# Gated state-space mixer with squeeze-excite gate and quantized residual convolutions

A Trainium2 kernel in raw Bass, and a series of changes to it. Each change is traced through the code, then its result is given.

The batch of eight images is held as 128 partitions (two halves of 64 channels) by four images of 256 tokens, and each engine runs one straight-line instruction stream. The tensor engine computes projections, chunked state-space products, transposes and nine-tap convolutions into the eight banks of `ps`, whose banks are reused under many names. The scalar engine applies activations and evacuates banks, the vector engine does statistics, scans, gating and rounding, and the GPSIMD engine takes part of the elementwise work. Named semaphores, raised when the producing instruction completes, order the hand-overs between engines and the reuse of a bank that another engine has read. At the end the first convolution runs in the three groups of `IMAGES`, the second takes images 0 and 1 together and then images 2 and 3 one by one, and the sync engine stores `o_sb` in three pieces.

## The inputs

The reference program's inputs, by name, type and shape:

~~~text
x: float32 [8, 64, 16, 16]
L0_conv_in_proj_w: float32 [324, 64]
L0_conv_conv_w: float32 [128, 4]
L0_conv_conv_b: float32 [128]
L0_conv_dt_bias: float32 [4]
L0_conv_A_log: float32 [4]
L0_conv_D: float32 [4]
L0_conv_norm_w: float32 [64]
L0_conv_out_proj_w: float32 [64, 128]
L0_conv_se_w1: float32 [16, 64]
L0_conv_se_b1: float32 [16]
L0_conv_se_w2: float32 [64, 16]
L0_conv_se_b2: float32 [64]
L1_conv_bn1_g: float32 [64]
L1_conv_bn1_b: float32 [64]
L1_conv_bn1_m: float32 [64]
L1_conv_bn1_v: float32 [64]
L1_conv_conv1_w: float32 [64, 64, 3, 3]
L1_conv_bn2_g: float32 [64]
L1_conv_bn2_b: float32 [64]
L1_conv_bn2_m: float32 [64]
L1_conv_bn2_v: float32 [64]
L1_conv_conv2_w: float32 [64, 64, 3, 3]
L1_conv_threshold: float32 [1]
~~~

## The kernel

This version passes the check below. Parts that the changes do not touch are left out, as marked.

~~~python
from contextlib import ExitStack
import numpy as np
import concourse.bass as bass
from concourse import mybir
ALU = mybir.AluOpType
ACT = mybir.ActivationFunctionType
AX = mybir.AxisListType
F32 = mybir.dt.float32
BF16 = mybir.dt.bfloat16
P = 128
BATCH, CH, SIDE = 8, 64, 16
TOK = SIDE * SIDE
HALF_B = BATCH // 2
COLS = HALF_B * TOK
BANK = 512
HEADS, HDIM, NST, TAPS = 4, 16, 32, 4
CHUNK = 64
TILES = BATCH * TOK // P
IH = TILES * HEADS
PSIDE = SIDE + 2
W33 = 9 * CH
PARTS = 3
GRP = 16
GROUPS = IH // GRP
SELK = 2 * PARTS * GRP
EPS = 1e-5
MAGIC = 1.5 * 2.0 ** 23
LEVELS = 255.0
_z = (1 + np.cos(np.pi * (np.arange(64) + 0.5) / 64)) / 18
_s = np.sqrt(_z)
SERIES = [float(c) for c in np.polyfit(_z, np.arctanh(_s) / _s, 6)]
V_CWX, V_CBX = 0, 4
V_CWB, V_CBB = 5, 9
V_CWC, V_CBC = 10, 14
V_D, V_NW = 15, 16
# ... lines 36 to 38 left out
V_TH = 27
V_DTB, V_ALOG = 28, 32
V_PAIR = 36
V_N = 36 + P
K_ID, K_HALF, K_ROW, K_ES, K_EM, K_DELTA, K_SEL = 0, 128, 256, 320, 448, 480, 544
K_N = 576
A_XS, A_B, A_C, A_DT, A_Z = 0, 128, 384, 640, 648
A_N = 776
B_Z0, B_X0, B_O1, B_O2, B_F1, B_F2 = 0, 128, 256, 384, 512, 544
B_N = 672
def build(nc, x, wa, wb, vec, cst, c1n, c1t, c2t, out):
    with ExitStack() as ctx:
        def sb(name, shape, dt=F32):
            return ctx.enter_context(nc.sbuf_tensor(name, shape, dt))
        def sem(name):
            return ctx.enter_context(nc.semaphore(name))
# ... lines 55 to 138 left out
        xtap0 = qb[:, 0:2, :]
        qc = sb("qc", [P, HALF_B, TOK])
        x0_sb = qc[:, :, :].rearrange("p b t -> p (b t)")
        h1 = sb("h1", [P, HALF_B, PSIDE, PSIDE], BF16)
        h2 = sb("h2", [P, HALF_B, PSIDE, PSIDE], BF16)
        o_sb = sb("o_sb", [P, HALF_B, TOK])
        preload = sb("preload", [P, 1])
        wk1 = sb("wk1", [P, 9, 2, CH], BF16)
        wk2 = sb("wk2", [P, 9, 2, CH], BF16)
        wst = sb("wst", [P, 4, 6])
        wmv = sb("wmv", [P, 2, 2])
        aw = sb("aw", [P, 2])
        mxr = sb("mxr", [1, 1])
        sc = sb("sc", [P, 64])
        bnp = sb("bnp", [P, 8])
        ps = ctx.enter_context(nc.psum_tensor("ps", [P, 8, BANK], F32))
        XS, BB, CB, DTB, ZB, STAT, WARM = (0, 1), 2, 3, 4, (5, 6), 7, 6
        SPREAD, XTB = (2, 3), (0, 1)
        GB, BTB = (5, 6), 7
        Z0B, X0B = (5, 7), (6, 4)
        SB, YA, YI, OUT_T, SSQ, PO = (2, 3), (0, 1), (5, 6), (5, 6), (2, 3), (4, 7)
        SE, C1, C2 = (0, 1), (7, 2, 3), (5, 6, 2)
        IMAGES = (slice(1, 2), slice(0, 1), slice(2, 4))
        ld_x0, ld_x1, ld_wa, ld_vec, ld_cst, ld_wb = (sem(n) for n in ("ld_x0", "ld_x1", "ld_wa", "ld_vec", "ld_cst", "ld_wb"))
        ld_w1n, ld_w1t, ld_w2t = (sem(n) for n in ("ld_w1n", "ld_w1t", "ld_w2t"))
        st_out = sem("st_out")
        dve_step, pool_step = sem("dve_step"), sem("pool_step")
        zero_bf, zero_dam, zero_m_dve, zero_mm, zero_xdz, zero_h, zero_c, zero_conv, zero_wk = (
            sem(n) for n in ("zero_bf", "zero_dam", "zero_m_dve", "zero_mm", "zero_xdz", "zero_h", "zero_c", "zero_conv", "zero_wk"))
        sel_ready, delta_ready = sem("sel_ready"), sem("delta_ready")
        mv_ready, msq_ready, gm_ready, var_ready, rstd_ready, nbias_ready, u_dve, u_act = (
            sem(n) for n in ("mv_ready", "msq_ready", "gm_ready", "var_ready", "rstd_ready", "nbias_ready", "u_dve", "u_act"))
        xs_proj, b_proj, c_proj, dt_proj, z_proj, z0_proj, x0_proj = (
            sem(n) for n in ("xs_proj", "b_proj", "c_proj", "dt_proj", "z_proj", "z0_proj", "x0_proj"))
        x_tap0, x_tap1, x_two_taps, x_conv0, x_conv1, b_tap, c_tap, b_conv, c_conv, x_silu, b_silu, c_silu = (
# ... lines 174 to 188 left out
        s4_ready, f1_ready, f1_sb, f2_ready, sg_ready, x1_ready = (
            sem(n) for n in ("s4_ready", "f1_ready", "f1_sb", "f2_ready", "sg_ready", "x1_ready"))
        relu1, h1_ready, conv1, relu2, h2_ready, conv2, o_done = (
            sem(n) for n in ("relu1", "h1_ready", "conv1", "relu2", "h2_ready", "conv2", "o_done"))
        clipped = sem("clipped")
        a4_ready, aw_ready, w_mm, w_dve, w_act = (sem(n) for n in ("a4_ready", "aw_ready", "w_mm", "w_dve", "w_act"))
# ... lines 195 to 198 left out
        def tile(j, b, k, h=0):
            return 8 * j + 4 * b + 2 * k + h
        def wide(ap, n):
            return ap.unsqueeze(2).broadcast_to([ap.shape[0], ap.shape[1], n])
        @block.sync
        def _(sp):
            sp.dma_start(x_sb[:, 0:2, :], x[:, 0:2, :]).then_inc(ld_x0, 16)
            sp.dma_start(vc[:, :], vec).then_inc(ld_vec, 16)
            sp.dma_start(wa_sb[:, :], wa).then_inc(ld_wa, 16)
            sp.dma_start(w2t[:, :], c2t).then_inc(ld_w2t, 16)
            sp.dma_start(w1t[:, :], c1t).then_inc(ld_w1t, 16)
            for m, bs in enumerate((slice(0, 2), slice(2, 3), slice(3, 4))):
                sp.wait_ge(o_done, m + 1)
                sp.dma_start(out[:, bs, :], o_sb[:, bs, :]).then_inc(st_out, 16)
            sp.wait_ge(st_out, 48)
        @block.tensor
        def _(pe):
            mul = nc.tensor.matmul
            def pair_stats(bank, col, turn):
                o = ps[:, bank, col:col + 2 * HALF_B].rearrange("p (b e) -> p b e", e=2)
                pe.wait_ge(mv_ready, turn)
                mul(o, pair, mv[:, :, :], start=True, stop=False)
                pe.wait_ge(msq_ready, turn)
                mul(o[:, :, 1], pair, msq[:, :], start=False, stop=True).then_inc(gm_ready, 1)
            def keep_warm(count, bank=WARM):
                for _ in range(count):
                    mul(ps[:, bank, :], zbf[:, 0:P], zbf[:, :], start=True, stop=True)
            pe.wait_ge(zero_bf, 1)
            keep_warm(10)
# ... lines 228 to 230 left out
            pe.wait_ge(ld_wa, 16)
            for j in range(2):
                for b in range(2):
                    if b == 0:
                        pe.wait_ge(u_dve, j + 1)
                    else:
                        pe.wait_ge(u_act, j + 1)
                    for k in range(2):
                        col = HEADS * tile(j, b, k)
                        last = mul(ps[:, DTB, col:col + 8], u[:, 2 * j + b, P * k:P * k + P], wa_sb[:, A_DT:A_DT + 8],
                                   start=True, stop=True)
            last.then_inc(dt_proj, 1)
            pe.wait_ge(var_ready, 1)
            pe.wait_ge(aw_ready, 1)
            pe.wait_ge(ld_cst, 16)
            nc.tensor.transpose(ps[0:1, STAT, 8:8 + CH], aw[0:CH, 1:2], ident[0:CH, 0:CH])
            mul(ps[:, STAT, 0:1], pair, aw[:, 0:1], start=True, stop=True).then_inc(w_mm, 1)
            for m in range(2):
                mul(ps[:, XS[m], :], wa_sb[:, A_XS:A_XS + P], u[:, 2 * m:2 * m + 2, :], start=True, stop=True).then_inc(xs_proj, 1)
            pe.wait_ge(w_dve, 1)
            mul(ps[0:CH, STAT, 80:81], one_row, mxr[:, :], start=True, stop=True)
            mul(ps[CH:P, STAT, 80:81], one_row, mxr[:, :], start=True, stop=True).then_inc(w_mm, 1)
            for bank, col, done in ((BB, A_B, b_proj), (CB, A_C, c_proj)):
                for q in range(4):
                    j = q % 2
                    at = col + P * j + 32 * q
                    last = mul(ps[32 * q:32 * q + 32, bank, :], wa_sb[:, at:at + 32], u[:, 2 * j:2 * j + 2, :],
                               start=True, stop=True)
                last.then_inc(done, 1)
            pe.wait_ge(w_dve, 2)
            mul(ps[:, STAT, 96:99], half_ones, sc[:, 8:11], start=True, stop=True).then_inc(w_mm, 1)
            keep_warm(4)
            for m in range(2):
                mul(ps[:, ZB[m], :], wa_sb[:, A_Z:A_Z + P], u[:, 2 * m:2 * m + 2, :], start=True, stop=True).then_inc(z_proj, 1)
            pe.wait_ge(dt_arg, 1)
            pe.wait_ge(da_ready, 2)
            mul(ps[:, DTB, 256:320], dam[:, :], cs[:, K_DELTA:K_DELTA + CHUNK], start=True, stop=True)
            pe.wait_ge(parts_ready, 2)
            pe.wait_ge(sel_ready, 2)
            for g in range(GROUPS):
                last = mul(ps[0:SELK, DTB, CHUNK * g:CHUNK * g + CHUNK],
                           damp[:, g, :, :, :].rearrange("p c a e -> p (c a e)"), rsel[:, :], start=True, stop=True)
            last.then_inc(row_ready, 1)
            def spread_rows(g):
                if g >= 2:
                    pe.wait_ge(scanned, g - 1)
                j, i4 = divmod(g, 4)
                o = ps[:, SPREAD[g % 2], :].rearrange("p (b h t) -> p b h t", b=2, t=CHUNK)
                for head in range(HEADS):
                    last = mul(o[:, :, head, :], sel[:, HEADS * i4 + head, :], rows3[:, 2 * j:2 * j + 2, :], start=True, stop=True)
                last.then_inc(spread, 1)
            def inner_products(b, c):
                k, c2 = divmod(c, 2)
                return mul(ps[64 * c2:64 * c2 + 64, GB[b], 256 * k:256 * k + 256], bc[:, b, CHUNK * c:CHUNK * c + CHUNK],
                           cblk[:, b, c, :, :], start=True, stop=True)
            def x_to_tokens(j):
                pe.wait_ge(x_silu, 2 - j)
                for b in range(2):
                    for k in range(2):
                        col = P * (2 * b + k)
                        last = nc.tensor.transpose(ps[:, XTB[j], col:col + P], xc[:, 2 * j + b, P * k:P * k + P], ident)
                last.then_inc(xt_ready, 1)
# ... lines 293 to 295 left out
            def gate_z(m):
                mul(ps[:, Z0B[m], :], wb_sb[:, B_Z0:B_Z0 + P], u[:, 2 * m:2 * m + 2, :], start=True, stop=True).then_inc(z0_proj, 1)
            def gate_x(m):
                mul(ps[:, X0B[m], :], wb_sb[:, B_X0:B_X0 + P], u[:, 2 * m:2 * m + 2, :], start=True, stop=True).then_inc(x0_proj, 1)
            pe.wait_ge(ld_wb, 16)
            pe.wait_ge(silu_z, 1)
# ... lines 302 to 308 left out
            pe.wait_ge(emr_ready, 1)
            mul(ps[:, DTB, 448:480], cs[:, K_ES:K_ES + P], emr[:, :], start=True, stop=True).then_inc(pt_ready, 1)
            spread_rows(2)
            pe.wait_ge(w_dve, 3)
            mul(ps[:, STAT, 112:114], half_ones, sc[:, 16:18], start=True, stop=True).then_inc(w_mm, 1)
            spread_rows(3)
            spread_rows(4)
# ... lines 316 to 320 left out
            def inner_pair(part):
                b, c = divmod(2 * part, 4)
                inner_products(b, c)
                inner_products(b, c + 1).then_inc(g_ready, 1)
# ... lines 325 to 354 left out
            def inside(j, b):
                for k in range(2):
                    for e in range(2):
                        for h in range(2):
                            for pr in range(2):
                                q0 = 64 * h + 32 * pr
                                i, head = tile(j, b, k, h), 2 * pr + e
                                col = P * (2 * b + k)
                                mul(ps[q0:q0 + 32, YA[j], col:col + P], xdz[:, i, head, :, :], mm[:, i, head, :, :],
                                    start=(b, k, e) == (0, 0, 0), stop=False)
            pe.wait_ge(xd_ready, 4)
            pe.wait_ge(m_dve, 1)
# ... lines 367 to 372 left out
            for j in range(2):
                for b in range(2):
                    for c in range(4):
# ... lines 376 to 378 left out
                        if c == 0:
                            last = mul(o, zbf[:, 0:CHUNK], zbf[:, 0:P], start=True, stop=True)
                        else:
                            last = mul(o, csilu[:, b, CHUNK * c:CHUNK * c + CHUNK], hblk[:, c - 1, b, j, :, :], start=True, stop=True)
                last.then_inc(yi_ready, 1)
            def from_states(j):
                pe.wait_ge(yp_ready, j + 1)
                for b in range(2):
                    for k in range(2):
                        col = P * (2 * b + k)
                        i = tile(j, b, k)
                        last = mul(ps[:, YA[j], col:col + P], yp[:, i:i + 2, :].rearrange("p h e -> p (h e)"), ident,
                                   start=False, stop=(b, k) == (1, 1))
                last.then_inc(ya_ready, 1)
            pe.wait_ge(m_dve, 2)
            pe.wait_ge(m_pool, 2)
            inside(0, 1)
            from_states(0)
            pe.wait_ge(m_dve, 3)
            pe.wait_ge(m_pool, 3)
            inside(1, 0)
            pe.wait_ge(m_dve, 4)
            pe.wait_ge(m_pool, 4)
            inside(1, 1)
            pe.wait_ge(h_ready, 1)
            from_states(1)
            def gated_share(m, bs=(0, 1)):
                pe.wait_ge(gated0, m + 1)
                for b in bs:
                    mul(ps[:, PO[m], TOK * b:TOK * b + TOK], wb_sb[:, B_O1:B_O1 + P],
                        g0[:, BANK * m + TOK * b:BANK * m + TOK * b + TOK], start=(b == 0), stop=False)
            pe.wait_ge(norm_w_ready, 1)
            pe.wait_ge(h_ready, 1)
            for j in range(2):
                pe.wait_ge(yp_ready, 2)
                pe.wait_ge(ysq_ready, j + 1)
                for t in range(4):
                    at = slice(BANK * j + P * t, BANK * j + P * t + P)
                    last = mul(ps[:, SSQ[j], 2 * t:2 * t + 2], ysq[:, at], half_ones[:, 0:P:CH], start=True, stop=True)
                last.then_inc(ssq_ready, 1)
                for t in range(4):
                    at = slice(BANK * j + P * t, BANK * j + P * t + P)
                    last = mul(ps[:, OUT_T[j], P * t:P * t + P], yg[:, at], wo2[:, :], start=True, stop=True)
                last.then_inc(out_t, 1)
                if j == 0:
                    gated_share(0)
            def out_sums(j):
                pe.wait_ge(on_ready, j + 1)
                mul(ps[:, SE[j], 16:18], wb_sb[:, B_O1:B_O1 + P], g0s[:, 2 * j:2 * j + 2], start=True, stop=False)
                for b in range(2):
                    for k in range(2):
                        i = tile(j, b, k)
                        last = mul(ps[:, SE[j], 16 + b:17 + b], on[:, i:i + 2, :].rearrange("p h e -> p (h e)"), ones[:, :],
                                   start=False, stop=(b, k) == (1, 1))
                last.then_inc(osum_ready, 1)
            def back(j, *ts):
                for t in ts:
                    i = 8 * j + 2 * t
                    last = mul(ps[:, PO[j], P * t:P * t + P], on[:, i:i + 2, :].rearrange("p h e -> p (h e)"), ident,
                               start=False, stop=(t == 3))
                return last
            pe.wait_ge(yg_ready, 2)
            pe.wait_ge(g0_sum, 1)
            out_sums(0)
            back(0, 0, 1)
            out_sums(1)
            gated_share(1, [0])
            pe.wait_ge(s4_ready, 1)
            mul(ps[0:32, SE[0], 0:4], wb_sb[:, B_F1:B_F1 + 32], s4[:, :], start=True, stop=True).then_inc(f1_ready, 1)
            back(0, 2, 3).then_inc(o_ready, 1)
            pe.wait_ge(f1_sb, 1)
            mul(ps[:, SE[1], 0:4], wb_sb[0:32, B_F2:B_F2 + P], f1[:, :], start=True, stop=True).then_inc(f2_ready, 1)
            gated_share(1, [1])
            back(1, 0, 1, 2, 3).then_inc(o_ready, 1)
            keep_warm(12)
            pair_stats(SE[0], 8, 2)
            keep_warm(15)
            def conv(o, wk, src, bs):
                for tap in range(9):
                    dy, dx = divmod(tap, 3)
                    last = mul(o, wk[:, tap, :, :], src[:, bs, dy:dy + SIDE, dx:dx + SIDE], start=(tap == 0), stop=(tap == 8))
                return last
            pe.wait_ge(wq_ready, 2)
            for turn, bs in enumerate(IMAGES):
                pe.wait_ge(h1_ready, turn + 1)
                conv(ps[:, C1[turn], 0:TOK * (bs.stop - bs.start)], wk1, h1, bs).then_inc(conv1, 1)
            pe.wait_ge(wq_ready, 4)
            pe.wait_ge(h2_ready, 2)
            conv(ps[:, C2[0], :], wk2, h2, slice(0, 2)).then_inc(conv2, 1)
            pe.wait_ge(h2_ready, 3)
            for b in (2, 3):
                conv(ps[:, C2[b - 1], 0:TOK], wk2, h2, slice(b, b + 1)).then_inc(conv2, 1)
        @block.scalar
        def _(act):
            go = nc.scalar.activation
            act.dma_start(x_sb[:, 2:4, :], x[:, 2:4, :]).then_inc(ld_x1, 16)
            act.dma_start(w1n[:, :], c1n).then_inc(ld_w1n, 16)
            act.dma_start(cs[:, :], cst).then_inc(ld_cst, 16)
            act.dma_start(wb_sb[:, :], wb).then_inc(ld_wb, 16)
            act.wait_ge(zero_bf, 1)
            go(cblk[:, :, :, :, :].rearrange("p b c q t -> p (b c) (q t)"),
               zbf[:, 0:4 * CHUNK].unsqueeze(1).broadcast_to([P, 8, 4 * CHUNK]), ACT.Copy).then_inc(zero_c, 1)
# ... lines 481 to 483 left out
            go(aexp[:, :], vc[:, V_ALOG:V_ALOG + HEADS], ACT.Exp).then_inc(a_ready, 1)
            act.wait_ge(nbias_ready, 1)
            for b in (1, 3):
                go(u[:, b, :], x_sb[:, b, :], ACT.Identity, scale=rstd[:, b:b + 1], bias=nbias[:, b:b + 1]).then_inc(u_act, 1)
# ... lines 488 to 504 left out
            for c2 in range(2):
                s = slice(64 * c2, 64 * c2 + 64)
                go(dam[s, IH * c2:IH * c2 + IH], dtp[s, :], ACT.Exp, scale=-1.0).then_inc(da_ready, 1)
            for k in range(1, TAPS - 1):
                go(btap[:, k, :, :], b_src, ACT.Copy, scale=vc[:, V_CWB + k:V_CWB + k + 1]).then_inc(b_tap, 1)
            for m in range(2):
                act.wait_ge(z_proj, m + 1)
                go(sz[:, BANK * m:BANK * m + BANK], ps[:, ZB[m], :], ACT.Silu).then_inc(silu_z, 1)
            for k in range(TAPS - 1):
                go(xtap1[:, k, :, :], ps[:, XS[1], :].rearrange("p (b t) -> p b t", b=2), ACT.Copy,
# ... lines 515 to 525 left out
            act.wait_ge(z0_proj, 1)
            go(sg0[:, 0:BANK], ps[:, Z0B[0], :], ACT.Silu).then_inc(z0_silu, 1)
            def x_silu_of(m, done):
                act.wait_ge(done, 1)
                go(xc[:, 2 * m:2 * m + 2, :], xc[:, 2 * m:2 * m + 2, :], ACT.Silu).then_inc(x_silu, 1)
# ... lines 531 to 534 left out
            def g_out(b):
                act.wait_ge(g_ready, 2 * b + 2)
                o = gsb[:, :, :].rearrange("p (j b k h) t -> p b k h j t", j=2, b=2, k=2)[:, b]
                src = ps[:, GB[b], :].rearrange("p (k h j t) -> p k h j t", k=2, h=2, j=2)
                for k in range(2):
                    go(o[:, k], src[:, k], ACT.Copy).then_inc(g_sb, 1)
# ... lines 541 to 546 left out
            for m in range(2):
                if m == 1:
                    act.wait_ge(z0_proj, 2)
                    go(sg0[:, BANK:COLS], ps[:, Z0B[1], :], ACT.Silu)
                act.wait_ge(x0_proj, m + 1)
                go(x0_sb[:, BANK * m:BANK * m + BANK], ps[:, X0B[m], :], ACT.Copy).then_inc(gate_sb, 1)
            act.wait_ge(h_ready, 1)
            act.wait_ge(zero_h, 1)
            for q in (2, 3):
                s = slice(32 * q, 32 * q + 32)
                go(hblk[s, :, :, q % 2, q // 2, :], hc[s, :, :, :], ACT.Copy).then_inc(hb_act, 1)
            go(preload[:, :], vc[:, V_V1:V_V1 + 1], ACT.Sqrt)
            def signed_weights(c, w, wk):
                act.wait_ge(zero_wk, 2)
                act.wait_ge(w_int, c + 1)
                for h in range(2):
                    s = slice(64 * h, 64 * h + 64)
                    go(wk[s, :, h, :], w[s, :].rearrange("p (a c) -> p a c", c=CH), ACT.Copy, scale=2.0, bias=-LEVELS).then_inc(wq_ready, 1)
            for j in range(2):
                act.wait_ge(yg_ready, j + 1)
                go(ysq[:, BANK * j:BANK * j + BANK], yg[:, BANK * j:BANK * j + BANK], ACT.Square).then_inc(ysq_ready, 1)
            for j in range(2):
                act.wait_ge(ms_ready, j + 1)
                go(sd[:, 8 * j:8 * j + 8], ms[:, 8 * j:8 * j + 8], ACT.Sqrt).then_inc(sd_ready, 1)
            go(preload[:, :], vc[:, V_V1:V_V1 + 1], ACT.Sigmoid)
            act.wait_ge(std_ready, 1)
            for c, (w, ld) in enumerate(((w1t, ld_w1t), (w2t, ld_w2t))):
                act.wait_ge(ld, 16)
                go(w[:, :], w[:, :], ACT.Identity, scale=sc[:, 40 + c:41 + c], bias=sc[:, 44 + c:45 + c]).then_inc(w_norm, 1)
            act.wait_ge(f1_ready, 1)
            go(f1[:, :], ps[0:32, SE[0], 0:4], ACT.Relu, scale=1.0 / TOK, bias=vc[0:32, V_SB1:V_SB1 + 1]).then_inc(f1_sb, 1)
            act.wait_ge(f2_ready, 1)
            go(sg[:, :], ps[:, SE[1], 0:4], ACT.Sigmoid, bias=vc[:, V_SB2:V_SB2 + 1]).then_inc(sg_ready, 1)
            signed_weights(0, w1t, wk1)
            act.wait_ge(a4_ready, 2)
            for b in (0, 2):
                go(qa[:, b, :], x1[:, b, :], ACT.Relu, scale=a4[:, b:b + 1], bias=b4[:, b:b + 1]).then_inc(relu1, 1)
            signed_weights(1, w2t, wk2)
            act.wait_ge(bn_ready, 1)
            for turn, bs in enumerate(IMAGES):
                n_b = bs.stop - bs.start
                act.wait_ge(conv1, turn + 1)
                go(qc[:, bs, :], ps[:, C1[turn], 0:TOK * n_b].rearrange("p (b t) -> p b t", b=n_b), ACT.Relu,
                   scale=bnp[:, 2:3], bias=bnp[:, 3:4]).then_inc(relu2, 1)
        @block.vector
        def _(dve):
            n = [0]
            def seal(ins):
                n[0] += 1
                ins.then_inc(dve_step, 1)
                dve.wait_ge(dve_step, n[0])
            vec_ = nc.vector
            ts, tt, stt = vec_.tensor_scalar, vec_.tensor_tensor, vec_.scalar_tensor_tensor
            def channel_stats(turn):
                for b in range(HALF_B):
                    last = vec_.bn_aggr(mv[:, b, :], st[:, b, :])
                last.then_inc(mv_ready, 1)
                dve.wait_ge(mv_ready, turn)
                tt(msq[:, :], mv[:, :, 0], mv[:, :, 0], ALU.mult).then_inc(msq_ready, 1)
            def group_stats(bank, col, turn):
                g = ps[:, bank, col:col + 2 * HALF_B].rearrange("p (b e) -> p b e", e=2)
                dve.wait_ge(gm_ready, turn)
                seal(vec_.tensor_copy(gmean[:, :], g[:, :, 0]))
                seal(stt(gvar[:, :], gmean[:, :], -1.0, gmean[:, :], ALU.mult, ALU.mult))
                stt(gvar[:, :], g[:, :, 1], EPS, gvar[:, :], ALU.add, ALU.add).then_inc(var_ready, 1)
            def negative_bias(turn):
                dve.wait_ge(rstd_ready, turn)
                stt(nbias[:, :], gmean[:, :], -1.0, rstd[:, :], ALU.mult, ALU.mult).then_inc(nbias_ready, 1)
            vec_.memset(ones[:, :], 1.0)
            seal(vec_.memset(zrow[:, :], 0.0))
            vec_.memset(zbf[:, :], 0.0).then_inc(zero_bf, 1)
            vec_.memset(mm[0:64, 0:TILES // 2, :, 1, :], 0.0).then_inc(zero_m_dve, 1)
            for m, ld in enumerate((ld_x0, ld_x1)):
                dve.wait_ge(ld, 16)
                for b in (2 * m, 2 * m + 1):
                    last = vec_.bn_stats(st[:, b, :], x_sb[:, b, :])
            seal(last)
            channel_stats(1)
            dve.wait_ge(ld_w1n, 16)
            seal(vec_.tensor_reduce(aw[:, 0:1], w1n[:, :], AX.X, ALU.add, apply_absolute_value=True))
            group_stats(STAT, 0, 1)
            vec_.tensor_reduce(aw[:, 1:2], w1n[:, :], AX.X, ALU.max, apply_absolute_value=True).then_inc(aw_ready, 1)
            negative_bias(1)
            dve.wait_ge(nbias_ready, 1)
            for b in (0, 2):
                ts(u[:, b, :], x_sb[:, b, :], rstd[:, b:b + 1], nbias[:, b:b + 1], ALU.mult, ALU.add).then_inc(u_dve, 1)
            dve.wait_ge(ld_w2t, 16)
            for c, w in enumerate((w1n, w2t)):
                for h in range(2):
                    last = vec_.bn_stats(wst[:, 2 * c + h, :], w[:, W33 // 2 * h:W33 // 2 * (h + 1)])
            seal(last)
            for c in range(2):
                last = vec_.bn_aggr(wmv[:, c, :], wst[:, 2 * c:2 * c + 2, :])
            dve.wait_ge(dt_proj, 1)
            dt_b = vc[:, V_DTB:V_DTB + HEADS].unsqueeze(1).broadcast_to([P, TILES, HEADS])
            tt(dtx[:, :].rearrange("p (i h) -> p i h", h=HEADS), ps[:, DTB, 0:IH].rearrange("p (i h) -> p i h", h=HEADS),
# ... lines 643 to 672 left out
            def c_earlier_tap(k):
                d = TAPS - 1 - k
                return stt(cc[:, :, d:], ps[:, CB, :].rearrange("p (b t) -> p b t", b=2)[:, :, 0:TOK - d],
                           vc[:, V_CWC + k:V_CWC + k + 1], cc[:, :, d:], ALU.mult, ALU.add)
            def x_earlier_tap(k):
                d = TAPS - 1 - k
                return stt(xc[:, 0:2, d:], ps[:, XS[0], :].rearrange("p (b t) -> p b t", b=2)[:, :, 0:TOK - d],
                           vc[:, V_CWX + k:V_CWX + k + 1], xc[:, 0:2, d:], ALU.mult, ALU.add)
# ... lines 681 to 717 left out
            def products(g):
                dve.wait_ge(spread, g + 1)
                dst = ell[:, g // 4, g % 4, :, :, :].rearrange("p b h t -> p (b h t)")
                vec_.tensor_tensor_scan(dst, ps[:, SPREAD[g % 2], :], delta[:, :], 0.0, ALU.mult, ALU.add).then_inc(scanned, 1)
            def chunk_decays(j):
                dve.wait_ge(scanned, 4 * j + 4)
                return vec_.tensor_copy(l_end[:, 8 * j:8 * j + 8, :].rearrange("p (b i) h -> p b i h", b=2),
                                        ell[:, j, :, :, :, CHUNK - 1].rearrange("p i b h -> p b i h"))
# ... lines 726 to 740 left out
            def dt_x(j):
                dve.wait_ge(xt_ready, 2 - j)
                src = ps[:, XTB[j], :].rearrange("p (i r e d) -> p i r e d", r=2, e=2, d=HDIM)
                for e in range(2):
                    i8 = slice(8 * j, 8 * j + 8)
                    tt(xdz_v[:, i8, :, e, e, :], src[:, :, :, e, :],
                       dt_v[:, i8, :, e].unsqueeze(3).broadcast_to([P, 8, 2, HDIM]), ALU.mult).then_inc(xd_ready, 1)
# ... lines 748 to 761 left out
            def blocks(j, b):
                i4 = slice(8 * j + 4 * b, 8 * j + 4 * b + 4)
                g = gsb[0:64, i4, :].unsqueeze(2).broadcast_to([64, 4, HEADS, CHUNK])
                tt(mm[0:64, i4, :, 0, :], ell[0:64, j, :, b, :, :], g, ALU.mult).then_inc(m_dve, 1)
# ... lines 766 to 774 left out
            def decay(dst, src, c):
                for b in range(2):
                    last = tt(dst[:, b, :].rearrange("p (h e) -> p h e", e=HDIM), src[:, b, :].rearrange("p (h e) -> p h e", e=HDIM),
                              wide(ebv[:, b, c, :], HDIM), ALU.mult)
                seal(last)
# ... lines 780 to 789 left out
            def decayed(j):
                dve.wait_ge(yi_ready, j + 1)
                tt(yp[:, 8 * j:8 * j + 8, :].rearrange("p i (h e) -> p (i h) e", e=HDIM),
                   ps[:, YI[j], :].rearrange("p (i e) -> p i e", e=HDIM), wide(pt[:, 32 * j:32 * j + 32], HDIM),
                   ALU.mult).then_inc(yp_ready, 1)
            def gated_y(j):
                at = slice(BANK * j, BANK * j + BANK)
                dve.wait_ge(ya_ready, j + 1)
                seal(stt(y1[:, at], xc[:, 2 * j:2 * j + 2, :].rearrange("p b t -> p (b t)"), vc[:, V_D:V_D + 1], ps[:, YA[j], :],
                         ALU.mult, ALU.add))
                tt(yg[:, at], y1[:, at], sz[:, at], ALU.mult).then_inc(yg_ready, 1)
            def integer_weights(c, w):
                dve.wait_ge(w_norm, c + 1)
                seal(ts(w[:, :], w[:, :], 1.0, -1.0, ALU.min, ALU.max))
                seal(ts(w[:, :], w[:, :], 1.0, LEVELS / 2, ALU.add, ALU.mult))
                ts(w[:, :], w[:, :], MAGIC, MAGIC, ALU.add, ALU.subtract).then_inc(w_int, 1)
# ... lines 806 to 811 left out
            dve.wait_ge(gated0, 2)
            vec_.tensor_reduce(g0s[:, :], g0[:, :].rearrange("p (b t) -> p b t", b=HALF_B), AX.X, ALU.add).then_inc(g0_sum, 1)
            gated_y(1)
            def mean_square(j):
                dve.wait_ge(ssq_ready, j + 1)
                ts(ms[:, 8 * j:8 * j + 8], ps[:, SSQ[j], 0:8], 1.0 / CH, EPS, ALU.mult, ALU.add).then_inc(ms_ready, 1)
            mean_square(0)
            vec_.memset(wk1[:, :, :, :], 0.0).then_inc(zero_wk, 1)
            for j in range(2):
                at = slice(8 * j, 8 * j + 8)
                dve.wait_ge(sd_ready, j + 1)
                seal(vec_.reciprocal(r0[:, at], sd[:, at]))
# ... lines 824 to 831 left out
                tt(on[:, at, :], ps[:, OUT_T[j], :].rearrange("p (i e) -> p i e", e=CH), wide(rr[:, at], CH), ALU.mult).then_inc(on_ready, 1)
            vec_.memset(wk2[:, :, :, :], 0.0).then_inc(zero_wk, 1)
            dve.wait_ge(osum_ready, 2)
            for j in range(2):
                last = vec_.tensor_copy(s4[:, 2 * j:2 * j + 2], ps[:, SE[j], 16:18])
            last.then_inc(s4_ready, 1)
            integer_weights(0, w1t)
            dve.wait_ge(sg_ready, 1)
            def residual(b):
                if b % 2 == 0:
                    dve.wait_ge(o_ready, b // 2 + 1)
                stt(x1[:, b, :], ps[:, PO[b // 2], TOK * (b % 2):TOK * (b % 2) + TOK], sg[:, b:b + 1], x_sb[:, b, :],
                    ALU.mult, ALU.add).then_inc(x1_ready, 1)
            residual(0)
            for b in range(HALF_B):
                if b < HALF_B - 1:
                    residual(b + 1)
                dve.wait_ge(x1_ready, b + 1)
                last = vec_.bn_stats(st[:, b, :], x1[:, b, :])
            seal(last)
            channel_stats(2)
            group_stats(SE[0], 8, 2)
            integer_weights(1, w2t)
            negative_bias(2)
            dve.wait_ge(bn_ready, 1)
            ts(a4[:, :], rstd[:, :], bnp[:, 0:1], None, ALU.mult).then_inc(a4_ready, 1)
            dve.wait_ge(nbias_ready, 2)
            ts(b4[:, :], nbias[:, :], bnp[:, 0:1], bnp[:, 1:2], ALU.mult, ALU.add).then_inc(a4_ready, 1)
            dve.wait_ge(a4_ready, 2)
            dve.wait_ge(zero_conv, 1)
            def bn_affine(b):
                return ts(qa[:, b, :], x1[:, b, :], a4[:, b:b + 1], b4[:, b:b + 1], ALU.mult, ALU.add)
            def clip(bs):
                return ts(qb[:, bs, :], qa[:, bs, :], 0.0, LEVELS, ALU.max, ALU.min)
            def round_off(bs):
                ts(h1[:, bs, 1:1 + SIDE, 1:1 + SIDE], qb[:, bs, :].rearrange("p b (y x) -> p b y x", x=SIDE), MAGIC, MAGIC,
                   ALU.add, ALU.subtract).then_inc(h1_ready, 1)
            one, zero, pair_23 = IMAGES
            seal(bn_affine(1))
            clip(one).then_inc(clipped, 1)
            bn_affine(3)
            dve.wait_ge(clipped, 1)
            round_off(one)
            dve.wait_ge(relu1, 1)
            seal(clip(zero))
            round_off(zero)
            dve.wait_ge(relu1, 2)
            seal(clip(pair_23))
            round_off(pair_23)
            seal(ts(onep[:, :], rstd[:, :], 1.0, None, ALU.add))
            for b in range(HALF_B):
                last = ts(res[:, b, :], x1[:, b, :], onep[:, b:b + 1], nbias[:, b:b + 1], ALU.mult, ALU.add)
            seal(last)
            dve.wait_ge(h1_ready, 3)
            for turn, bs in enumerate(IMAGES):
                dve.wait_ge(relu2, turn + 1)
                seal(ts(qb[:, bs, :], qc[:, bs, :], LEVELS, MAGIC, ALU.min, ALU.add))
                ts(h2[:, bs, 1:1 + SIDE, 1:1 + SIDE], qb[:, bs, :].rearrange("p b (y x) -> p b y x", x=SIDE), MAGIC, None,
                   ALU.subtract).then_inc(h2_ready, 1)
            for m, (bank, bs) in enumerate(((C2[0], slice(0, 2)), (C2[1], slice(2, 3)), (C2[2], slice(3, 4)))):
                w = TOK * (bs.stop - bs.start)
                dve.wait_ge(conv2, m + 1)
                stt(o_sb[:, bs, :].rearrange("p b t -> p (b t)"), ps[:, bank, 0:w], 1.0 / (LEVELS * LEVELS),
                    res[:, bs, :].rearrange("p b t -> p (b t)"), ALU.mult, ALU.add).then_inc(o_done, 1)
        @block.gpsimd
        def _(pool):
            n = [0]
            def seal(ins):
                n[0] += 1
                ins.then_inc(pool_step, 1)
                pool.wait_ge(pool_step, n[0])
# ... lines 903 to 908 left out
            seal(gp.memset(mm[64:P, 0:TILES // 2, :, 0, :], 0.0))
            pool.wait_ge(var_ready, 1)
            gp.tensor_tensor(rstd[:, :], gvar[:, :], mhalf[:, :], ALU.pow).then_inc(rstd_ready, 1)
            pool.wait_ge(rstd_ready, 1)
# ... lines 913 to 948 left out
            def blocks(j, b):
                i4 = slice(8 * j + 4 * b, 8 * j + 4 * b + 4)
                g = gsb[64:P, i4, :].unsqueeze(2).broadcast_to([64, 4, HEADS, CHUNK])
                gp.tensor_tensor(mm[64:P, i4, :, 1, :], ell[64:P, j, :, b, :, :], g, ALU.mult).then_inc(m_pool, 1)
# ... lines 953 to 960 left out
            for m in range(2):
                at = slice(BANK * m, BANK * m + BANK)
                gp.tensor_tensor(g0[:, at], sg0[:, at], x0_sb[:, at], ALU.mult).then_inc(gated0, 1)
                pool.wait_ge(gated0, m + 1)
            pool.wait_ge(ld_vec, 16)
            pool.wait_ge(ld_wb, 16)
            gp.tensor_scalar(wo2[:, :], wb_sb[:, B_O2:B_O2 + P], vc[:, V_NW:V_NW + 1], None, ALU.mult).then_inc(norm_w_ready, 1)
            pool.wait_ge(norm_w_ready, 1)
            seal(gp.memset(h1[:, :, :, :], 0.0))
            gp.memset(h2[:, :, :, :], 0.0).then_inc(zero_conv, 1)
            pool.wait_ge(zero_conv, 1)
            pool.wait_ge(w_dve, 4)
# ... lines 973 to 1005 left out
            pool.wait_ge(bn_ready, 1)
            pool.wait_ge(var_ready, 2)
            gp.tensor_tensor(rstd[:, :], gvar[:, :], mhalf[:, :], ALU.pow).then_inc(rstd_ready, 1)
def constants():
# ... lines 1010 to 1024 left out
def twice(w):
    k, n = w.shape
    o = np.zeros((2, k, 2, n), w.dtype)
    o[0, :, 0] = w
    o[1, :, 1] = w
    return o.reshape(2 * k, 2 * n)
def kernel(x, L0_conv_in_proj_w, L0_conv_conv_w, L0_conv_conv_b, L0_conv_dt_bias, L0_conv_A_log, L0_conv_D, L0_conv_norm_w,
# ... lines 1032 to 1057 left out
    for col, s, rep in ((V_CWX, slice(0, 64), 2), (V_CWB, slice(64, 96), 4), (V_CWC, slice(96, 128), 4)):
        vec[:, col:col + TAPS] = np.tile(cw[s], (rep, 1))
        vec[:, col + TAPS] = np.tile(cb[s], rep)
    vec[:, V_D] = np.tile(np.repeat(np.asarray(L0_conv_D), HDIM), 2)
    for col, a in ((V_NW, L0_conv_norm_w), (V_G1, L1_conv_bn1_g), (V_B1, L1_conv_bn1_b), (V_M1, L1_conv_bn1_m),
                   (V_V1, L1_conv_bn1_v), (V_G2, L1_conv_bn2_g), (V_B2, L1_conv_bn2_b), (V_M2, L1_conv_bn2_m),
                   (V_V2, L1_conv_bn2_v), (V_SB2, L0_conv_se_b2)):
        vec[:, col] = np.tile(np.asarray(a), 2)
    vec[0:32, V_SB1] = np.tile(np.asarray(L0_conv_se_b1), 2)
# ... lines 1067 to 1072 left out
    arrays = {
        "x_in": np.asarray(x).reshape(2, HALF_B, CH, TOK).transpose(0, 2, 1, 3).reshape(P, HALF_B, TOK),
        "wa_in": wa, "wb_in": wb, "vec_in": vec, "cst_in": constants(),
        "c1n_in": np.tile(w1.reshape(CH, W33), (2, 1)),
        "c1t_in": np.tile(w1.transpose(1, 2, 3, 0).reshape(CH, W33), (2, 1)),
        "c2t_in": np.tile(w2.transpose(1, 2, 3, 0).reshape(CH, W33), (2, 1)),
# ... lines 1079 to 1081 left out
    args = [nc.dram_tensor(k, a.shape, F32, kind="ExternalInput").ap() for k, a in arrays.items()]
    out = nc.dram_tensor("out", (P, HALF_B, TOK), F32, kind="ExternalOutput").ap()
# ... lines 1084 to 1087 left out
~~~

## The check

Each version is built for the chip and then run in the instruction-level simulator with its race detector on. The run must end, and the outputs must be finite and agree with the reference within bounds. A version can fail by a data race (a PSUM bank conflict among them), a semaphore race, a deadlock, NaN or inf, wrong values, a read of memory that it has not written, or a refusal by the build. The simulator fills memory that was never written with NaN and refuses most reads of bytes that still belong to an earlier tile.

## Change 1, to the kernel above

~~~diff
--- before.py
+++ after.py
@@ -157,8 +157,7 @@
         GB, BTB = (5, 6), 7
         Z0B, X0B = (5, 7), (6, 4)
         SB, YA, YI, OUT_T, SSQ, PO = (2, 3), (0, 1), (5, 6), (5, 6), (2, 3), (4, 7)
-        SE, C1, C2 = (0, 1), (7, 2, 3), (5, 6, 2)
-        IMAGES = (slice(1, 2), slice(0, 1), slice(2, 4))
+        SE, C1, C2 = (0, 1), (2, 3), (5, 6, 2)
         ld_x0, ld_x1, ld_wa, ld_vec, ld_cst, ld_wb = (sem(n) for n in ("ld_x0", "ld_x1", "ld_wa", "ld_vec", "ld_cst", "ld_wb"))
         ld_w1n, ld_w1t, ld_w2t = (sem(n) for n in ("ld_w1n", "ld_w1t", "ld_w2t"))
         st_out = sem("st_out")
@@ -402,11 +401,9 @@
             inside(1, 1)
             pe.wait_ge(h_ready, 1)
             from_states(1)
-            def gated_share(m, bs=(0, 1)):
+            def gated_share(m):
                 pe.wait_ge(gated0, m + 1)
-                for b in bs:
-                    mul(ps[:, PO[m], TOK * b:TOK * b + TOK], wb_sb[:, B_O1:B_O1 + P],
-                        g0[:, BANK * m + TOK * b:BANK * m + TOK * b + TOK], start=(b == 0), stop=False)
+                mul(ps[:, PO[m], :], wb_sb[:, B_O1:B_O1 + P], g0[:, BANK * m:BANK * m + BANK], start=True, stop=False)
             pe.wait_ge(norm_w_ready, 1)
             pe.wait_ge(h_ready, 1)
             for j in range(2):
@@ -442,13 +439,12 @@
             out_sums(0)
             back(0, 0, 1)
             out_sums(1)
-            gated_share(1, [0])
+            gated_share(1)
             pe.wait_ge(s4_ready, 1)
             mul(ps[0:32, SE[0], 0:4], wb_sb[:, B_F1:B_F1 + 32], s4[:, :], start=True, stop=True).then_inc(f1_ready, 1)
             back(0, 2, 3).then_inc(o_ready, 1)
             pe.wait_ge(f1_sb, 1)
             mul(ps[:, SE[1], 0:4], wb_sb[0:32, B_F2:B_F2 + P], f1[:, :], start=True, stop=True).then_inc(f2_ready, 1)
-            gated_share(1, [1])
             back(1, 0, 1, 2, 3).then_inc(o_ready, 1)
             keep_warm(12)
             pair_stats(SE[0], 8, 2)
@@ -459,13 +455,16 @@
                     last = mul(o, wk[:, tap, :, :], src[:, bs, dy:dy + SIDE, dx:dx + SIDE], start=(tap == 0), stop=(tap == 8))
                 return last
             pe.wait_ge(wq_ready, 2)
-            for turn, bs in enumerate(IMAGES):
-                pe.wait_ge(h1_ready, turn + 1)
-                conv(ps[:, C1[turn], 0:TOK * (bs.stop - bs.start)], wk1, h1, bs).then_inc(conv1, 1)
+            pe.wait_ge(h1_ready, 1)
+            conv(ps[:, C1[0], TOK:2 * TOK], wk1, h1, slice(1, 2))
+            pe.wait_ge(h1_ready, 2)
+            conv(ps[:, C1[0], 0:TOK], wk1, h1, slice(0, 1)).then_inc(conv1, 1)
+            pe.wait_ge(h1_ready, 3)
+            conv(ps[:, C1[1], :], wk1, h1, slice(2, 4)).then_inc(conv1, 1)
             pe.wait_ge(wq_ready, 4)
+            pe.wait_ge(h2_ready, 1)
+            conv(ps[:, C2[0], :], wk2, h2, slice(0, 2)).then_inc(conv2, 1)
             pe.wait_ge(h2_ready, 2)
-            conv(ps[:, C2[0], :], wk2, h2, slice(0, 2)).then_inc(conv2, 1)
-            pe.wait_ge(h2_ready, 3)
             for b in (2, 3):
                 conv(ps[:, C2[b - 1], 0:TOK], wk2, h2, slice(b, b + 1)).then_inc(conv2, 1)
         @block.scalar
@@ -583,10 +582,9 @@
                 go(qa[:, b, :], x1[:, b, :], ACT.Relu, scale=a4[:, b:b + 1], bias=b4[:, b:b + 1]).then_inc(relu1, 1)
             signed_weights(1, w2t, wk2)
             act.wait_ge(bn_ready, 1)
-            for turn, bs in enumerate(IMAGES):
-                n_b = bs.stop - bs.start
-                act.wait_ge(conv1, turn + 1)
-                go(qc[:, bs, :], ps[:, C1[turn], 0:TOK * n_b].rearrange("p (b t) -> p b t", b=n_b), ACT.Relu,
+            for m in range(2):
+                act.wait_ge(conv1, m + 1)
+                go(qc[:, 2 * m:2 * m + 2, :], ps[:, C1[m], :].rearrange("p (b t) -> p b t", b=2), ACT.Relu,
                    scale=bnp[:, 2:3], bias=bnp[:, 3:4]).then_inc(relu2, 1)
         @block.vector
         def _(dve):
@@ -612,6 +610,7 @@
             def negative_bias(turn):
                 dve.wait_ge(rstd_ready, turn)
                 stt(nbias[:, :], gmean[:, :], -1.0, rstd[:, :], ALU.mult, ALU.mult).then_inc(nbias_ready, 1)
+                dve.wait_ge(nbias_ready, turn)
             vec_.memset(ones[:, :], 1.0)
             seal(vec_.memset(zrow[:, :], 0.0))
             vec_.memset(zbf[:, :], 0.0).then_inc(zero_bf, 1)
@@ -627,7 +626,6 @@
             group_stats(STAT, 0, 1)
             vec_.tensor_reduce(aw[:, 1:2], w1n[:, :], AX.X, ALU.max, apply_absolute_value=True).then_inc(aw_ready, 1)
             negative_bias(1)
-            dve.wait_ge(nbias_ready, 1)
             for b in (0, 2):
                 ts(u[:, b, :], x_sb[:, b, :], rstd[:, b:b + 1], nbias[:, b:b + 1], ALU.mult, ALU.add).then_inc(u_dve, 1)
             dve.wait_ge(ld_w2t, 16)
@@ -855,7 +853,6 @@
             negative_bias(2)
             dve.wait_ge(bn_ready, 1)
             ts(a4[:, :], rstd[:, :], bnp[:, 0:1], None, ALU.mult).then_inc(a4_ready, 1)
-            dve.wait_ge(nbias_ready, 2)
             ts(b4[:, :], nbias[:, :], bnp[:, 0:1], bnp[:, 1:2], ALU.mult, ALU.add).then_inc(a4_ready, 1)
             dve.wait_ge(a4_ready, 2)
             dve.wait_ge(zero_conv, 1)
@@ -866,7 +863,7 @@
             def round_off(bs):
                 ts(h1[:, bs, 1:1 + SIDE, 1:1 + SIDE], qb[:, bs, :].rearrange("p b (y x) -> p b y x", x=SIDE), MAGIC, MAGIC,
                    ALU.add, ALU.subtract).then_inc(h1_ready, 1)
-            one, zero, pair_23 = IMAGES
+            one, zero, pair_23 = slice(1, 2), slice(0, 1), slice(2, 4)
             seal(bn_affine(1))
             clip(one).then_inc(clipped, 1)
             bn_affine(3)
@@ -882,9 +879,11 @@
             for b in range(HALF_B):
                 last = ts(res[:, b, :], x1[:, b, :], onep[:, b:b + 1], nbias[:, b:b + 1], ALU.mult, ALU.add)
             seal(last)
-            dve.wait_ge(h1_ready, 3)
-            for turn, bs in enumerate(IMAGES):
-                dve.wait_ge(relu2, turn + 1)
+            for m in range(2):
+                bs = slice(2 * m, 2 * m + 2)
+                dve.wait_ge(relu2, m + 1)
+                if m == 0:
+                    dve.wait_ge(h1_ready, 3)
                 seal(ts(qb[:, bs, :], qc[:, bs, :], LEVELS, MAGIC, ALU.min, ALU.add))
                 ts(h2[:, bs, 1:1 + SIDE, 1:1 + SIDE], qb[:, bs, :].rearrange("p b (y x) -> p b y x", x=SIDE), MAGIC, None,
                    ALU.subtract).then_inc(h2_ready, 1)
~~~

The change puts images 0 and 1 of the first convolution into one bank, regroups `conv1`, `relu2` and `h2_ready` into two steps, merges `gated_share(1)`, and moves the `nbias_ready` wait into `negative_bias`. Two things are to be checked: whether image 1's sum in `C1[0]` survives image 0's `start=True`, and whether each wait on `conv1`, `relu2` and `h2_ready` matches the images finished by then.

Each call of `conv` is a separate group of nine matmuls, with `start=True` at tap 0. Image 1 goes first, into columns 256:512 of `C1[0]`, bank 2; image 0 follows in columns 0:256. The Trainium skill's page "PSUM — Partial Sum Buffer" says that a starting matmul clears the bank's written-bits, not its data. Image 1's ninth tap is issued before image 0 starts, so its finished sum stays.

Image 0's group raises `conv1` to 1. Matmuls complete in program order (the Trainium skill, "TensorE: Matmul & The Clock Gate"), so that count covers both images when the scalar engine reads all of bank 2. `conv1` 2 covers images 2 and 3 in bank 3. `relu2` and then `h2_ready` count the same pairs, and the tensor engine waits for 1 before `slice(0, 2)` and 2 before the rest. Image 3 reuses bank 2 as `C2[2]`, behind `h2_ready` 2 and so behind the read of that bank.

The merged `gated_share(1)` writes all 512 columns before `back(1, 0, 1, 2, 3)` adds, and `negative_bias` waits for its own increment.

Verdict: it passes the check.

Result: the version passed the check.

## Change 2, to the kernel above

~~~diff
--- before.py
+++ after.py
@@ -583,10 +583,9 @@
                 go(qa[:, b, :], x1[:, b, :], ACT.Relu, scale=a4[:, b:b + 1], bias=b4[:, b:b + 1]).then_inc(relu1, 1)
             signed_weights(1, w2t, wk2)
             act.wait_ge(bn_ready, 1)
-            for turn, bs in enumerate(IMAGES):
-                n_b = bs.stop - bs.start
+            for turn, (m, bs) in enumerate(((0, slice(1, 2)), (0, slice(0, 1)), (1, slice(2, 4)))):
                 act.wait_ge(conv1, turn + 1)
-                go(qc[:, bs, :], ps[:, C1[turn], 0:TOK * n_b].rearrange("p (b t) -> p b t", b=n_b), ACT.Relu,
+                go(qc[:, bs, :], ps[:, C1[m], :].rearrange("p (b t) -> p b t", b=2)[:, bs.start - 2 * m:bs.stop - 2 * m, :], ACT.Relu,
                    scale=bnp[:, 2:3], bias=bnp[:, 3:4]).then_inc(relu2, 1)
         @block.vector
         def _(dve):
~~~

The change makes the scalar engine's `relu2` loop read images 0 and 1 as column halves of `C1[0]` and images 2 and 3 from `C1[1]`. Two things are to be checked: whether the bank and columns read on each turn are those that `conv` filled for that image, and whether each `conv1` count waited for covers the bank then read.

`C1` is `(7, 2, 3)`, and the tensor engine still follows `IMAGES`: image 1 goes to bank 7, columns 0:256, image 0 to bank 2, columns 0:256, and images 2 and 3 to bank 3. On turn 0 the new loop has `m` 0 and `bs.start` 1, so it reads columns 256:512 of bank 7. Bank 7 is also `PO[1]`, and those columns hold image 3's sum from `gated_share(1, [1])` and `back(1, 0, 1, 2, 3)`; the Trainium skill's page "PSUM — Partial Sum Buffer" says a starting matmul leaves such data in place. That becomes image 1 of `qc`.

Turn 1 stores image 1's sum as image 0. Turn 2 reads bank 2, giving image 2 the sum of image 0 and image 3 the columns outside it. This loop does not read bank 3.

The counts do hold: bank 7 is complete at `conv1` 1 and bank 2 at 2, while the turns wait for 1, 2 and 3. Nothing races, and the misplaced images pass through `h2` and the second convolution into `o_sb` as wrong outputs.

Verdict: it gives wrong values.

Result: the version gave wrong values.

~~~text
output 0 (8, 64, 16, 16): relative error 9.334e-01 (under 2e-2 is asked for); farthest at (1, 39, 11, 13): -7.096795082092285 for 45.10924530029297
~~~

## Change 3, to the kernel above

~~~diff
--- before.py
+++ after.py
@@ -240,7 +240,7 @@
                         last = mul(ps[:, DTB, col:col + 8], u[:, 2 * j + b, P * k:P * k + P], wa_sb[:, A_DT:A_DT + 8],
                                    start=True, stop=True)
             last.then_inc(dt_proj, 1)
-            pe.wait_ge(var_ready, 1)
+            pe.wait_ge(nbias_ready, 1)
             pe.wait_ge(aw_ready, 1)
             pe.wait_ge(ld_cst, 16)
             nc.tensor.transpose(ps[0:1, STAT, 8:8 + CH], aw[0:CH, 1:2], ident[0:CH, 0:CH])
~~~

The change makes the tensor engine wait for `nbias_ready` instead of `var_ready` before its weight-statistics writes into bank `STAT`. Two things are to be checked: whether `nbias_ready` at 1 implies that the reads of `STAT` in `group_stats` have finished, and whether `negative_bias(1)` can reach its increment without any tensor-engine work behind the new wait.

`group_stats(STAT, 0, 1)` reads bank 7 twice: in the sealed `tensor_copy` of `g[:, :, 0]`, and in the last `stt`, which takes `g[:, :, 1]` and raises `var_ready` on completion. The GPSIMD engine passes `pool.wait_ge(var_ready, 1)` before the `ALU.pow` that raises `rstd_ready`. `negative_bias(1)` waits for `rstd_ready` 1 before the `stt` that raises `nbias_ready`. Count 1 therefore has both bank reads behind it, and the transpose into `ps[0:1, STAT, 8:8 + CH]` and the matmul into column 0 cannot meet them. The operand `aw` keeps its own `aw_ready` wait.

Before the new wait the tensor engine runs the `DTB` loop, which passes `pe.wait_ge(u_dve, j + 1)` for `j` 0 and 1. The vector engine issues the two `ts` instructions that raise `u_dve` only after `dve.wait_ge(nbias_ready, 1)`. So `nbias_ready` already stands at 1 when the tensor engine arrives at `pe.wait_ge(nbias_ready, 1)`. The increment needs no work queued behind that wait, and no circle can form.

Verdict: it passes the check.

Result: the version passed the check.
